# Two residual graph layers with edge max-aggregation and layer normalisation

A Trainium2 kernel in Tile, and a series of changes to it. Each change is traced through the code, then its result is given.

The kernel counting-sorts 100,352 padded edges by destination: one-hot matmuls build a histogram and running bucket positions, and indirect DMAs from GpSimd scatter 128 edge rows at a time into the DRAM buffer `rows`. `edges(r)` then runs three times. Each run gathers table rows in sorted order, adds the edge-feature product for `r > 0`, takes a segmented running maximum on VectorE along the 784 steps of each partition, and stores it to `S`, and a per-partition carry to `carry[r]`. For each of 49 node tiles, `best` gathers a segment's last row and its carry, after which `norm`, `project` and `to_table`, as the round needs them, help update the node state and the next table. Node state stays in SBUF in `x_sb` and `h_sb`; `const`, `node` and `early` stay allocated to the end, while the sorting pools close before `work` opens. Tile generates the semaphores from the recorded tile accesses.

## The reference

~~~python
import numpy as np
import jax
import jax.numpy as jnp
def _softmax(x, axis=-1):
    return jax.nn.softmax(x, axis=axis)
def _gelu(x):
    return jax.nn.gelu(x, approximate=True)
def _silu(x):
    return jax.nn.silu(x)
def _sigmoid(x):
    return jax.nn.sigmoid(x)
def _layernorm(x, axis=-1, eps=1e-05):
    m = jnp.mean(x, axis=axis, keepdims=True)
    v = jnp.var(x, axis=axis, keepdims=True)
    return (x - m) / jnp.sqrt(v + eps)
def _scatter_add(tgt, idx, src, axis=0):
    return tgt.at[idx].add(src)
def _segment_sum(src, seg, n):
    return jax.ops.segment_sum(src, seg, n)
kernel_name = 'mk_gnn_resnorm_d2_gnn_r16_6e7d3a'
def setup_inputs(seed: int=0):
    np.random.seed(seed)
    _w = jnp.asarray
    def _rec_inputs():
        import jax
        import jax.numpy as jnp
        _gk = jax.random.key(seed)
        x = -0.0006008 + 1.001 * jax.random.normal(jax.random.fold_in(_gk, 1), (6250, 256), jnp.float32)
        src = jax.random.randint(jax.random.fold_in(_gk, 2), (100000,), 0, 6250, jnp.int32)
        dst = jnp.minimum((6250 * jax.random.uniform(jax.random.fold_in(_gk, 3), (100000,)) ** 2.0).astype(jnp.int32), 99999)
        _o = jnp.argsort(dst, stable=True)
        src = src[_o]
        dst = dst[_o]
        edge_attr_64 = -9.77346e-05 + 0.999888 * jax.random.normal(jax.random.fold_in(_gk, 12), (100000, 64), jnp.float32)
        return (x, src, dst, edge_attr_64)
    x, src, dst, edge_attr_64 = _rec_inputs()
    def _L0_gnn_setup():
        import jax, jax.numpy as jnp
        import numpy as np
        N_NODES = 625
        N_EDGES = 20000
        D = 256
        key = jax.random.key(seed)
        k1, k2, k3, k4, k5 = jax.random.split(key, 5)
        x = jax.random.normal(k1, (N_NODES, D), dtype=jnp.float32)
        src = jax.random.randint(k2, (N_EDGES,), 0, N_NODES, dtype=jnp.int32)
        dst = jax.random.randint(k3, (N_EDGES,), 0, N_NODES, dtype=jnp.int32)
        s = 1.0 / np.sqrt(D)
        theta_w = jax.random.uniform(k4, (D, D), jnp.float32, -s, s)
        theta_b = jnp.zeros((D,), jnp.float32)
        phi_w = jax.random.uniform(k5, (D, D), jnp.float32, -s, s)
        phi_b = jnp.zeros((D,), jnp.float32)
        return {'x': x, 'src': src, 'dst': dst, 'theta_w': theta_w, 'theta_b': theta_b, 'phi_w': phi_w, 'phi_b': phi_b}
    _L0_gnn_all = _L0_gnn_setup()
    _L0_gnn_in = {k: v for k, v in _L0_gnn_all.items() if k in ('theta_w', 'theta_b', 'phi_w', 'phi_b')}
    del _L0_gnn_all
    def _L1_gnn_setup():
        import jax, jax.numpy as jnp
        import numpy as np
        N_NODES = 3125
        N_EDGES = 50000
        FEAT = 256
        EDIM = 64
        OUT = 256
        key = jax.random.key(seed)
        ks = jax.random.split(key, 12)
        s_in = 1.0 / np.sqrt(FEAT)
        s_u = 1.0 / np.sqrt(OUT + EDIM)
        s_ro = 1.0 / np.sqrt(OUT)
        return {'x': jax.random.normal(ks[0], (N_NODES, FEAT), jnp.float32), 'he': jax.random.normal(ks[1], (N_EDGES, EDIM), jnp.float32), 'src': jax.random.randint(ks[2], (N_EDGES,), 0, N_NODES, jnp.int32), 'dst': jax.random.randint(ks[3], (N_EDGES,), 0, N_NODES, jnp.int32), 'W_in': jax.random.normal(ks[4], (FEAT, OUT), jnp.float32) * s_in, 'b_in': jnp.zeros((OUT,), jnp.float32), 'W_u0': jax.random.normal(ks[5], (OUT + EDIM, OUT), jnp.float32) * s_u, 'b_u0': jnp.zeros((OUT,), jnp.float32), 'W_u1': jax.random.normal(ks[6], (OUT + EDIM, OUT), jnp.float32) * s_u, 'b_u1': jnp.zeros((OUT,), jnp.float32), 'W_ro': jax.random.normal(ks[7], (OUT, OUT), jnp.float32) * s_ro, 'b_ro': jnp.zeros((OUT,), jnp.float32)}
    _L1_gnn_all = _L1_gnn_setup()
    _L1_gnn_in = {k: v for k, v in _L1_gnn_all.items() if k in ('W_in', 'b_in', 'W_u0', 'b_u0', 'W_u1', 'b_u1', 'W_ro', 'b_ro')}
    del _L1_gnn_all
    return {'x': x, 'src': src, 'dst': dst, 'edge_attr_64': edge_attr_64, 'L0_gnn_theta_w': _L0_gnn_in['theta_w'], 'L0_gnn_theta_b': _L0_gnn_in['theta_b'], 'L0_gnn_phi_w': _L0_gnn_in['phi_w'], 'L0_gnn_phi_b': _L0_gnn_in['phi_b'], 'L1_gnn_W_in': _L1_gnn_in['W_in'], 'L1_gnn_b_in': _L1_gnn_in['b_in'], 'L1_gnn_W_u0': _L1_gnn_in['W_u0'], 'L1_gnn_b_u0': _L1_gnn_in['b_u0'], 'L1_gnn_W_u1': _L1_gnn_in['W_u1'], 'L1_gnn_b_u1': _L1_gnn_in['b_u1'], 'L1_gnn_W_ro': _L1_gnn_in['W_ro'], 'L1_gnn_b_ro': _L1_gnn_in['b_ro']}
def reference(x, src, dst, edge_attr_64, L0_gnn_theta_w, L0_gnn_theta_b, L0_gnn_phi_w, L0_gnn_phi_b, L1_gnn_W_in, L1_gnn_b_in, L1_gnn_W_u0, L1_gnn_b_u0, L1_gnn_W_u1, L1_gnn_b_u1, L1_gnn_W_ro, L1_gnn_b_ro):
    import jax
    import jax.numpy as jnp
    def _L0_gnn_ref(x, src, dst, theta_w, theta_b, phi_w, phi_b):
        import jax, jax.numpy as jnp
        import numpy as np
        N_NODES = 625
        N_EDGES = 20000
        D = 256
        x_src = x[src]
        x_dst = x[dst]
        theta_x = (x_dst - x_src) @ theta_w.T + theta_b
        phi_x = x_src @ phi_w.T + phi_b
        e = jax.nn.relu(theta_x + phi_x)
        out = jax.ops.segment_max(e, dst, num_segments=x.shape[0])
        return jnp.where(jnp.isfinite(out), out, 0.0)
    def _L1_gnn_ref(x, he, src, dst, W_in, b_in, W_u0, b_u0, W_u1, b_u1, W_ro, b_ro):
        import jax, jax.numpy as jnp
        import numpy as np
        N_NODES = 3125
        N_EDGES = 50000
        FEAT = 256
        EDIM = 64
        OUT = 256
        n = x.shape[0]
        hv = x @ W_in + b_in
        deg = jax.ops.segment_sum(jnp.ones_like(dst, jnp.float32), dst, num_segments=n)
        has_in = (deg > 0)[:, None]
        for W, b in ((W_u0, b_u0), (W_u1, b_u1)):
            m = jnp.concatenate([hv[src], he], axis=-1)
            m = jax.nn.relu(m @ W + b)
            msg = jax.ops.segment_max(m, dst, num_segments=n)
            hv = jnp.where(has_in, msg + hv, hv)
        return jax.nn.relu(hv @ W_ro + b_ro)
    x = _layernorm(x + _L0_gnn_ref(x, src, dst, L0_gnn_theta_w, L0_gnn_theta_b, L0_gnn_phi_w, L0_gnn_phi_b), axis=-1)
    x = _layernorm(x + _L1_gnn_ref(x, edge_attr_64, src, dst, L1_gnn_W_in, L1_gnn_b_in, L1_gnn_W_u0, L1_gnn_b_u0, L1_gnn_W_u1, L1_gnn_b_u1, L1_gnn_W_ro, L1_gnn_b_ro), axis=-1)
    return x
~~~

## The kernel

This version passes the check below.

~~~python
from contextlib import ExitStack
import concourse.bass as bass
import concourse.tile as tile
from concourse import mybir
from concourse._compat import with_exitstack
from concourse.ap import dram_disjoint_views
F32 = mybir.dt.float32
BF16 = mybir.dt.bfloat16
I32 = mybir.dt.int32
AF = mybir.ActivationFunctionType
OP = mybir.AluOpType
AX = mybir.AxisListType
PSUM = bass.MemoryType.PSUM
DRAM = bass.MemoryType.DRAM
P = 128
N = 6250
D = 256
DE = 64
E = 100000
NT = 49
K = 8
GE = P * K
NG = -(-E // GE)
EP = NG * GE
STEPS = EP // P
W = DE + 2
PAD = P * NT - 1
BIG = 1.7e38
EPS = 1e-5
@with_exitstack
def gnn_kernel(
    ctx: ExitStack, tc: tile.TileContext, x, xT, src, dst, he, th_wT, th_b, ph_wT, ph_b,
    w_in, b_in, w_u0, b_u0, w_u1, b_u1, w_ro, b_ro, out,
):
    nc = tc.nc
    const = ctx.enter_context(tc.tile_pool(name="const", bufs=1))
    node = ctx.enter_context(tc.tile_pool(name="node", bufs=1))
    dram = ctx.enter_context(tc.tile_pool(name="dram", bufs=1, space=DRAM))
    psum = ctx.enter_context(tc.tile_pool(name="psum", bufs=2, space=PSUM))
    jmp = const.tile([P, P], I32)
    nc.gpsimd.iota(jmp, pattern=[[1, P]], base=0, channel_multiplier=-1)
    ident = const.tile([P, P], F32)
    nc.vector.tensor_scalar(ident, jmp, 0.0, None, OP.is_equal)
    below = const.tile([P, P], F32)
    nc.vector.tensor_scalar(below, jmp, 0.0, None, OP.is_lt)
    above = const.tile([P, P], F32)
    nc.vector.tensor_scalar(above, jmp, 0.0, None, OP.is_gt)
    part_i = const.tile([P, 1], I32)
    nc.gpsimd.iota(part_i, pattern=[[0, 1]], base=0, channel_multiplier=1)
    part = const.tile([P, 1], F32)
    nc.vector.tensor_copy(part, part_i)
    col_i = const.tile([P, P], I32)
    nc.gpsimd.iota(col_i, pattern=[[1, P]], base=0, channel_multiplier=0)
    col = const.tile([P, P], BF16)
    nc.vector.tensor_copy(col, col_i)
    ones = const.tile([P, NT], F32)
    nc.vector.memset(ones, 1.0)
    eps = const.tile([P, 1], F32)
    nc.vector.memset(eps, EPS)
    low = const.tile([P, D], F32)
    nc.vector.memset(low, -BIG)
    rows = nc.dram_tensor("rows", [EP, W], F32, kind="Internal").ap()
    ways = dram_disjoint_views(rows, K)
    S = dram.tile([EP, D], F32, name="S")
    table = [dram.tile([N, D], F32, name=f"table{r}") for r in range(3)]
    carry = [dram.tile([P + 1, D], F32, name=f"carry{r}") for r in range(3)]
    for r in range(3):
        nc.scalar.dma_start(carry[r][P:P + 1, :], low[0:1, :])
    has = const.tile([P, NT], F32)
    end_i = const.tile([P, NT], I32)
    car_i = const.tile([P, NT], I32)
    lim = const.tile([P, STEPS], F32)
    lim2 = const.tile([P, P], F32)
    order = const.tile([P, STEPS, 2], I32)
    x_sb = node.tile([P, NT, D], F32)
    h_sb = node.tile([P, NT, D], F32)
    def height(t):
        return min(P, N - t * P)
    def broadcast(v, name):
        t = const.tile([P, D], F32, name=name)
        nc.scalar.dma_start(t, v.partition_broadcast(P))
        return t
    def weight(w, name):
        t = const.tile([P, 2, D], F32, name=name)
        nc.scalar.dma_start(t, w.rearrange("(k p) f -> p k f", p=P))
        return t
    tb = broadcast(th_b, "tb")
    pb = broadcast(ph_b, "pb")
    nc.vector.tensor_add(tb, tb, pb)
    bin_sb = broadcast(b_in, "bin_sb")
    bu = [broadcast(b_u0, "bu0"), broadcast(b_u1, "bu1")]
    bro = broadcast(b_ro, "bro")
    win_sb = weight(w_in, "win_sb")
    wu = [weight(w_u0[:D, :], "wu0"), weight(w_u1[:D, :], "wu1")]
    wro_sb = weight(w_ro, "wro_sb")
    thph = const.tile([P, 2, 2, D], F32)
    nc.scalar.dma_start(thph[:, :, 1, :], th_wT.rearrange("(k p) f -> p k f", p=P))
    nc.scalar.dma_start(thph[:, :, 0, :], ph_wT.rearrange("(k p) f -> p k f", p=P))
    nc.vector.tensor_sub(thph[:, :, 0, :], thph[:, :, 0, :], thph[:, :, 1, :])
    whe = []
    for r, w in enumerate((w_u0, w_u1)):
        t = const.tile([P, 2, D], F32, name=f"whe{r}")
        nc.vector.memset(t, 0.0)
        for s in range(2):
            nc.scalar.dma_start(t[s * DE:(s + 1) * DE, s, :], w[D:, :])
        whe.append(t)
    early = ctx.enter_context(tc.tile_pool(name="early", bufs=1))
    for t in range(NT):
        n = height(t)
        nc.scalar.dma_start(x_sb[:n, t, :], x[t * P:t * P + n, :])
        xt = early.tile([P, 2, P], F32, name="xt", bufs=2)
        nc.scalar.dma_start(xt[:, :, :n], xT.rearrange("(k p) n -> p k n", p=P)[:, :, t * P:t * P + n])
        ps = psum.tile([P, 512], F32, tag="c", name="ps0", bufs=4)
        for k in range(2):
            nc.tensor.matmul(ps[:n, :], xt[:, k, :n], thph[:, k].rearrange("p a f -> p (a f)"),
                             start=(k == 0), stop=(k == 1))
        g0 = early.tile([P, D], F32, name="g", bufs=2)
        nc.scalar.copy(g0[:n], ps[:n, :D])
        nc.vector.tensor_add(h_sb[:n, t, :], ps[:n, D:], tb[:n])
        nc.scalar.dma_start(table[0][t * P:t * P + n, :], g0[:n])
    with tc.tile_pool(name="sort1", bufs=1) as one, tc.tile_pool(name="sort", bufs=2) as pool:
        full = NG - 1
        rest = (E - full * GE) // K
        d_i = one.tile([P, NG, K], I32)
        s_i = one.tile([P, NG, K], I32)
        nc.vector.memset(d_i[:, full, :], PAD)
        nc.vector.memset(s_i[:, full, :], 0)
        for t, a in ((d_i, dst), (s_i, src)):
            nc.sync.dma_start(t[:, :full, :], a[:full * GE].rearrange("(g p j) -> p g j", p=P, j=K))
            nc.sync.dma_start(t[:rest, full, :], a[full * GE:].rearrange("(p j) -> p j", j=K))
        d_f = one.tile([P, NG * K], F32)
        nc.vector.tensor_copy(d_f, d_i.rearrange("p g j -> p (g j)"))
        bits = one.tile([P, NG * K], I32)
        lo = one.tile([P, NG * K], BF16)
        hi = one.tile([P, NG * K], BF16)
        nc.vector.tensor_scalar(bits, d_i.rearrange("p g j -> p (g j)"), P - 1, None, OP.bitwise_and)
        nc.vector.tensor_copy(lo, bits)
        nc.vector.tensor_scalar(bits, d_i.rearrange("p g j -> p (g j)"), 7, None, OP.arith_shift_right)
        nc.vector.tensor_copy(hi, bits)
        def one_hot(g):
            cut = slice(g * K, (g + 1) * K)
            ol = pool.tile([P, K, P], BF16, name="ol")
            nc.vector.tensor_tensor(ol, col.unsqueeze(1).to_broadcast([P, K, P]),
                                    lo[:, cut].unsqueeze(2).to_broadcast([P, K, P]), OP.is_equal)
            oh = pool.tile([P, K, NT], BF16, name="oh")
            nc.vector.tensor_tensor(oh, col[:, :NT].unsqueeze(1).to_broadcast([P, K, NT]),
                                    hi[:, cut].unsqueeze(2).to_broadcast([P, K, NT]), OP.is_equal)
            return ol, oh
        hist = psum.tile([P, 512], F32, tag="a", name="hist")
        for g in range(NG):
            ol, oh = one_hot(g)
            for j in range(K):
                nc.tensor.matmul(hist[:, :NT], ol[:, j, :], oh[:, j, :], start=(g == 0 and j == 0),
                                 stop=(g == NG - 1 and j == K - 1))
        cnt = one.tile([P, NT], F32)
        nc.vector.tensor_copy(cnt, hist[:, :NT])
        nc.vector.tensor_scalar(has, cnt, 0.0, None, OP.is_gt)
        incl = one.tile([P, NT], F32)
        nc.vector.tensor_tensor_scan(incl, ones, cnt, 0.0, OP.mult, OP.add)
        before = psum.tile([P, 512], F32, tag="a", name="before")
        nc.tensor.matmul(before[:, :1], above, incl[:, NT - 1:NT], start=True, stop=True)
        base0 = one.tile([P, 1], F32)
        nc.vector.tensor_copy(base0, before[:, :1])
        stop = one.tile([P, NT], F32)
        nc.vector.tensor_scalar(stop, incl, base0, None, OP.add)
        start = one.tile([P, NT], F32)
        nc.vector.tensor_sub(start, stop, cnt)
        end = one.tile([P, NT], F32)
        nc.vector.tensor_scalar(end, stop, -1.0, 0.0, OP.add, OP.max)
        nc.vector.tensor_copy(end_i, end)
        quot_i = one.tile([P, NT], I32)
        nc.vector.tensor_scalar(quot_i, end, 1.0 / STEPS, None, OP.mult)
        owner = one.tile([P, NT], F32)
        nc.vector.tensor_copy(owner, quot_i)
        fix = one.tile([P, NT], F32)
        over = one.tile([P, NT], F32)
        nc.vector.scalar_tensor_tensor(over, owner, float(STEPS), end, OP.mult, OP.subtract)
        nc.vector.tensor_scalar(fix, over, 0.0, None, OP.is_gt)
        nc.vector.tensor_sub(owner, owner, fix)
        nc.vector.scalar_tensor_tensor(over, owner, float(STEPS), end, OP.mult, OP.subtract)
        nc.vector.tensor_scalar(fix, over, -float(STEPS), None, OP.is_le)
        nc.vector.tensor_add(owner, owner, fix)
        cross = one.tile([P, NT], F32)
        nc.vector.scalar_tensor_tensor(cross, owner, float(STEPS), start, OP.mult, OP.is_gt)
        which = one.tile([P, NT], F32)
        nc.vector.scalar_tensor_tensor(which, owner, -1.0 - P, cross, OP.add, OP.mult)
        nc.vector.tensor_scalar(car_i, which, float(P), None, OP.add)
        T = pool.tile([P, K + 1, NT], F32, name="T")
        nc.vector.tensor_copy(T[:, 0, :], start)
        for g in range(NG):
            n = P if g < full else rest
            row = pool.tile([P, GE], I32, name="row")
            if g == full:
                nc.vector.memset(row, PAD)
            nc.sync.dma_start(row[:, :n * K], dst[g * GE:g * GE + n * K].partition_broadcast(P))
            line = pool.tile([P, K, W], F32, name="line", bufs=4)
            if g == full:
                nc.vector.memset(line[:, :, :DE], 0.0)
            nc.sync.dma_start(line[:n, :, :DE], he[g * GE:g * GE + n * K, :].rearrange("(p j) f -> p j f", j=K))
            line_i = line.bitcast(I32)
            nc.scalar.copy(line_i[:, :, DE], s_i[:, g, :])
            nc.scalar.copy(line_i[:, :, DE + 1], d_i[:, g, :])
            ol, oh = one_hot(g)
            row_lo = pool.tile([P, GE], I32, name="row_lo")
            nc.vector.tensor_scalar(row_lo, row, P - 1, None, OP.bitwise_and)
            olT = pool.tile([P, K, P], F32, name="olT")
            nc.vector.tensor_scalar(olT, row_lo.rearrange("p (q j) -> p j q", j=K), part, None, OP.is_equal)
            delta = psum.tile([P, 512], F32, tag="b", name="delta")
            for j in range(K):
                nc.tensor.matmul(delta[:, j * NT:(j + 1) * NT], ol[:, j, :], oh[:, j, :], start=True, stop=True)
            for j in range(K):
                nc.vector.tensor_add(T[:, j + 1, :], T[:, j, :], delta[:, j * NT:(j + 1) * NT])
            look = psum.tile([P, 512], F32, tag="c", name="look", bufs=4)
            for j in range(K):
                nc.tensor.matmul(look[:, j * NT:(j + 1) * NT], olT[:, j, :], T[:, j, :], start=True, stop=True)
            if g < full:
                T_next = pool.tile([P, K + 1, NT], F32, name="T")
                nc.vector.tensor_copy(T_next[:, 0, :], T[:, K, :])
                T = T_next
            rank = pool.tile([P, K], F32, name="rank")
            same = pool.tile([P, P], F32, name="same")
            row_q = row.rearrange("p (q j) -> p j q", j=K)
            for j in range(K):
                nc.vector.scalar_tensor_tensor(same, row_q[:, j, :], d_f[:, g * K + j:g * K + j + 1], below,
                                               OP.is_equal, OP.mult, accum_out=rank[:, j:j + 1])
            pick = pool.tile([P, K, NT], F32, name="pick")
            nc.vector.tensor_tensor(pick, look[:, :K * NT].rearrange("p (j t) -> p j t", j=K), oh, OP.mult)
            base = pool.tile([P, K], F32, name="base")
            nc.vector.tensor_reduce(base, pick, AX.X, OP.add)
            pos = pool.tile([P, K], I32, name="pos", bufs=4)
            nc.vector.tensor_add(pos, base, rank)
            for j in range(K):
                nc.gpsimd.indirect_dma_start(
                    out=ways[j], out_offset=bass.IndirectOffsetOnAxis(ap=pos[:, j:j + 1], axis=0),
                    in_=line[:, j, :], in_offset=None)
        rows_i = rows.bitcast(I32)
        nc.sync.dma_start(order, rows_i.rearrange("(p s) w -> p s w", p=P)[:, :, DE:])
        keep = one.tile([P, STEPS], F32)
        nc.vector.memset(keep[:, 0:1], 1.0)
        nc.vector.tensor_tensor(keep[:, 1:], order[:, 1:, 1], order[:, :STEPS - 1, 1], OP.is_equal)
        nc.vector.tensor_scalar(lim, keep, 2.0 * BIG, -BIG, OP.mult, OP.add)
        whole = one.tile([P, 1], F32)
        nc.vector.tensor_reduce(whole, keep, AX.X, OP.min)
        last = one.tile([P, 1], I32)
        nc.vector.memset(last, -1)
        nc.sync.dma_start(last[1:, :], rows_i.rearrange("(p s) w -> p s w", p=P)[:P - 1, STEPS - 1, DE + 1:])
        link = one.tile([P, 1], F32)
        nc.vector.tensor_tensor(link, last, order[:, 0, 1:2], OP.is_equal)
        nc.vector.tensor_mul(link, link, whole)
        nc.vector.tensor_scalar(link, link, 2.0 * BIG, -BIG, OP.mult, OP.add)
        link_p = psum.tile([P, 512], F32, tag="a", name="link_p")
        nc.tensor.transpose(link_p[:, :P], link.to_broadcast([P, P]), ident)
        nc.vector.tensor_copy(lim2, link_p[:, :P])
    work = ctx.enter_context(tc.tile_pool(name="work", bufs=2))
    def edges(r):
        S_v = S.rearrange("(p s) f -> p s f", p=P)
        R_v = rows.rearrange("(p s) w -> p s w", p=P)
        prev = None
        for c in range(STEPS // K):
            run = work.tile([P, K, D], F32, name="run", bufs=5)
            for j in range(K):
                s = c * K + j
                nc.gpsimd.indirect_dma_start(
                    out=run[:, j, :], out_offset=None, in_=table[r],
                    in_offset=bass.IndirectOffsetOnAxis(ap=order[:, s, 0:1], axis=0))
            if r > 0:
                hr = work.tile([P, K, DE], F32, name="hr", bufs=3)
                nc.scalar.dma_start(hr, R_v[:, c * K:(c + 1) * K, :DE])
                hp = psum.tile([P, 512], F32, tag="a", name="hp")
                for q in range(K // 2):
                    nc.tensor.transpose(hp[:, q * P:(q + 1) * P], hr[:, 2 * q:2 * q + 2, :].rearrange("p s f -> p (s f)"), ident)
                hT = work.tile([P, K // 2, P], F32, name="hT")
                nc.scalar.copy(hT.rearrange("p q e -> p (q e)"), hp)
                for q in range(K // 2):
                    ps = psum.tile([P, 512], F32, tag="c", name="psh", bufs=4)
                    nc.tensor.matmul(ps, hT[:, q, :], whe[r - 1].rearrange("p s f -> p (s f)"),
                                     start=True, stop=True)
                    two = run[:, 2 * q:2 * q + 2, :].rearrange("p s f -> p (s f)")
                    nc.vector.tensor_add(two, two, ps)
            for j in range(K):
                s = c * K + j
                if s:
                    nc.vector.scalar_tensor_tensor(run[:, j, :], prev, lim[:, s:s + 1], run[:, j, :],
                                                   OP.min, OP.max)
                prev = run[:, j, :]
            nc.sync.dma_start(S_v[:, c * K:(c + 1) * K, :], run)
        lp = psum.tile([P, 512], F32, tag="b", name="lp")
        for k in range(2):
            nc.tensor.transpose(lp[:, k * P:(k + 1) * P], prev[:, k * P:(k + 1) * P], ident)
        cT = work.tile([P, 2, P], F32, name="cT")
        for k in range(2):
            nc.vector.tensor_tensor_scan(cT[:, k, :], lim2, lp[:, k * P:(k + 1) * P], -BIG, OP.min, OP.max)
        cp = psum.tile([P, 512], F32, tag="b", name="cp")
        for k in range(2):
            nc.tensor.transpose(cp[:, k * P:(k + 1) * P], cT[:, k, :], ident)
        cs = work.tile([P, D], F32, name="cs")
        nc.vector.tensor_copy(cs, cp[:, :D])
        nc.sync.dma_start(carry[r][:P, :], cs)
    def best(r, t, n):
        m = work.tile([P, D], F32, name="m", bufs=3)
        nc.gpsimd.indirect_dma_start(out=m[:n], out_offset=None, in_=S,
                                     in_offset=bass.IndirectOffsetOnAxis(ap=end_i[:n, t:t + 1], axis=0))
        v = work.tile([P, D], F32, name="v", bufs=3)
        nc.gpsimd.indirect_dma_start(out=v[:n], out_offset=None, in_=carry[r],
                                     in_offset=bass.IndirectOffsetOnAxis(ap=car_i[:n, t:t + 1], axis=0))
        nc.vector.tensor_max(m[:n], m[:n], v[:n])
        return m
    def norm(dest, a, n):
        st = work.tile([P, nc.vector.BN_STATS_DIM], F32, name="st")
        nc.vector.bn_stats(st[:n], a)
        mv = work.tile([P, nc.vector.BN_AGGR_DIM], F32, name="mv")
        nc.vector.bn_aggr(mv[:n], st[:n])
        sd = work.tile([P, 1], F32, name="sd")
        nc.scalar.activation(sd[:n], mv[:n, 1:2], AF.Sqrt, bias=eps[:n])
        rs = work.tile([P, 1], F32, name="rs")
        nc.vector.reciprocal(rs[:n], sd[:n])
        nc.vector.tensor_scalar(dest, a, mv[:n, 0:1], rs[:n], OP.subtract, OP.mult)
    def project(a, n, w):
        tp = psum.tile([P, 512], F32, tag="b", name="tp")
        for k in range(2):
            nc.tensor.transpose(tp[:, k * P:k * P + n], a[:, k * P:(k + 1) * P], ident[:n, :n])
        aT = work.tile([P, 2, P], F32, name="aT", bufs=3)
        nc.scalar.copy(aT[:, :, :n], tp[:, :2 * P].rearrange("p (k e) -> p k e", k=2)[:, :, :n])
        ps = psum.tile([P, 512], F32, tag="c", name="psp", bufs=4)
        for k in range(2):
            nc.tensor.matmul(ps[:n, :D], aT[:, k, :n], w[:, k, :], start=(k == 0), stop=(k == 1))
        return ps[:n, :D]
    def to_table(r, t, n):
        ps = project(h_sb[:n, t, :], n, wu[r - 1])
        g1 = work.tile([P, D], F32, name="g", bufs=3)
        nc.vector.tensor_add(g1[:n], ps, bu[r - 1][:n])
        nc.scalar.dma_start(table[r][t * P:t * P + n, :], g1[:n])
    edges(0)
    for t in range(NT):
        n = height(t)
        m = best(0, t, n)
        nc.vector.tensor_add(m[:n], m[:n], h_sb[:n, t, :])
        nc.vector.tensor_scalar(m[:n], m[:n], 0.0, has[:n, t:t + 1], OP.max, OP.mult)
        nc.vector.tensor_add(m[:n], m[:n], x_sb[:n, t, :])
        norm(x_sb[:n, t, :], m[:n], n)
        ps = project(x_sb[:n, t, :], n, win_sb)
        nc.vector.tensor_add(h_sb[:n, t, :], ps, bin_sb[:n])
        to_table(1, t, n)
    for r in (1, 2):
        edges(r)
        for t in range(NT):
            n = height(t)
            m = best(r, t, n)
            nc.vector.tensor_scalar(m[:n], m[:n], 0.0, has[:n, t:t + 1], OP.max, OP.mult)
            nc.vector.tensor_add(h_sb[:n, t, :], h_sb[:n, t, :], m[:n])
            if r == 1:
                to_table(2, t, n)
            else:
                ps = project(h_sb[:n, t, :], n, wro_sb)
                o = work.tile([P, D], F32, name="g", bufs=3)
                nc.vector.tensor_add(o[:n], ps, bro[:n])
                nc.vector.scalar_tensor_tensor(o[:n], o[:n], 0.0, x_sb[:n, t, :], OP.max, OP.add)
                y = work.tile([P, D], F32, name="y")
                norm(y[:n], o[:n], n)
                nc.sync.dma_start(out[t * P:t * P + n, :], y[:n])
def kernel(x, src, dst, edge_attr_64, L0_gnn_theta_w, L0_gnn_theta_b, L0_gnn_phi_w, L0_gnn_phi_b,
           L1_gnn_W_in, L1_gnn_b_in, L1_gnn_W_u0, L1_gnn_b_u0, L1_gnn_W_u1, L1_gnn_b_u1,
           L1_gnn_W_ro, L1_gnn_b_ro):
    import numpy as np
    import concourse.bacc as bacc
    from concourse.bass_utils import run_bass_kernel_spmd
    given = [
        ("x", x), ("xT", np.asarray(x).T), ("src", src), ("dst", dst), ("he", edge_attr_64),
        ("theta_wT", np.asarray(L0_gnn_theta_w).T), ("theta_b", L0_gnn_theta_b),
        ("phi_wT", np.asarray(L0_gnn_phi_w).T), ("phi_b", L0_gnn_phi_b),
        ("W_in", L1_gnn_W_in), ("b_in", L1_gnn_b_in), ("W_u0", L1_gnn_W_u0), ("b_u0", L1_gnn_b_u0),
        ("W_u1", L1_gnn_W_u1), ("b_u1", L1_gnn_b_u1), ("W_ro", L1_gnn_W_ro), ("b_ro", L1_gnn_b_ro),
    ]
    nc = bacc.Bacc("TRN2", target_bir_lowering=False, num_devices=1)
    arrays, args = {}, []
    for name, a in given:
        a = np.ascontiguousarray(a)
        arrays[f"in_{name}"] = a
        args.append(nc.dram_tensor(f"in_{name}", a.shape, mybir.dt.from_np(a.dtype), kind="ExternalInput").ap())
    args.append(nc.dram_tensor("out", (N, D), F32, kind="ExternalOutput").ap())
    with tile.TileContext(nc) as tc:
        gnn_kernel(tc, *args)
    r = run_bass_kernel_spmd(nc, [arrays], core_ids=[0])
    return r.results[0]["out"]
~~~

## The check

Each version is built for the chip and then run in the instruction-level simulator with its race detector on. The run must end, and the outputs must be finite and agree with the reference within bounds. A version can fail by a data race (a PSUM bank conflict among them), a semaphore race, a deadlock, NaN or inf, wrong values, a read of memory that it has not written, or a refusal by the build. The simulator fills memory that was never written with NaN and refuses most reads of bytes that still belong to an earlier tile. Tile gives a tile its slot at its first write; tiles of one tag take their slots in the order in which the code first writes them, while other ready work may be reordered; a deadlock over slots is found when the kernel is built.

## Change 1, to the kernel above

~~~diff
--- before.py
+++ after.py
@@ -3,7 +3,6 @@
 import concourse.tile as tile
 from concourse import mybir
 from concourse._compat import with_exitstack
-from concourse.ap import dram_disjoint_views
 F32 = mybir.dt.float32
 BF16 = mybir.dt.bfloat16
 I32 = mybir.dt.int32
@@ -59,8 +58,7 @@
     nc.vector.memset(eps, EPS)
     low = const.tile([P, D], F32)
     nc.vector.memset(low, -BIG)
-    rows = nc.dram_tensor("rows", [EP, W], F32, kind="Internal").ap()
-    ways = dram_disjoint_views(rows, K)
+    rows = dram.tile([EP, W], F32, name="rows")
     S = dram.tile([EP, D], F32, name="S")
     table = [dram.tile([N, D], F32, name=f"table{r}") for r in range(3)]
     carry = [dram.tile([P + 1, D], F32, name=f"carry{r}") for r in range(3)]
@@ -230,9 +228,11 @@
             pos = pool.tile([P, K], I32, name="pos", bufs=4)
             nc.vector.tensor_add(pos, base, rank)
             for j in range(K):
-                nc.gpsimd.indirect_dma_start(
-                    out=ways[j], out_offset=bass.IndirectOffsetOnAxis(ap=pos[:, j:j + 1], axis=0),
+                st = nc.gpsimd.indirect_dma_start(
+                    out=rows, out_offset=bass.IndirectOffsetOnAxis(ap=pos[:, j:j + 1], axis=0),
                     in_=line[:, j, :], in_offset=None)
+                tc.declare_no_dep(st.ins, group="scatter", reason="positions are a permutation")
+                tc.add_to_no_dep_group("scatter", st.ins)
         rows_i = rows.bitcast(I32)
         nc.sync.dma_start(order, rows_i.rearrange("(p s) w -> p s w", p=P)[:, :, DE:])
         keep = one.tile([P, STEPS], F32)
~~~

The change makes `rows` a `dram` pool tile, replaces the `ways` views with scatters into the whole of `rows`, and puts these scatters in a no-dependency group. Two things are to be checked: whether every load of `rows` into `order`, `last` and `hr` still waits for all the scatters, and whether the scatters left unordered write distinct rows, `pos` being a permutation.

`rows` is now one tile of the `dram` pool, so Tile records every access to it. The 98 × 8 = 784 scatters write it, and `declare_no_dep` with `group="scatter"` removes edges only between a scatter and that group's members. The loads into `order`, `last` and `hr` never join the group. The declaration itself removes none of their read-after-write edges, so each is likely still ordered after the scatters. Writers of `line` and `pos` are outside the group too, so slot reuse stays ordered.

The Trainium skill's page "DMA: Bandwidth & Descriptors" says that nothing orders DMAs across the 16 engines, so unordered scatters must write different rows. `pos` adds `base` and `rank`. `base` is the bucket start plus all equal destinations in earlier columns, since `T[:, j + 1, :]` adds `delta`. `rank` counts equal destinations on lower partitions of the same column, through `below`. Two edges therefore never share a position. 784 × 128 = 100,352 = `EP` positions fill every row once, padding edges included, and the counts are exact in fp32.

Verdict: it passes the check.

Result: the version passed the check.

## Change 2, on top of change 1

~~~diff
--- before.py
+++ after.py
@@ -3,6 +3,7 @@
 import concourse.tile as tile
 from concourse import mybir
 from concourse._compat import with_exitstack
+from concourse.ap import dram_disjoint_views
 F32 = mybir.dt.float32
 BF16 = mybir.dt.bfloat16
 I32 = mybir.dt.int32
@@ -297,10 +298,10 @@
         nc.vector.tensor_copy(cs, cp[:, :D])
         nc.sync.dma_start(carry[r][:P, :], cs)
     def best(r, t, n):
-        m = work.tile([P, D], F32, name="m", bufs=3)
+        m = work.tile([P, D], F32, name="m", bufs=4)
         nc.gpsimd.indirect_dma_start(out=m[:n], out_offset=None, in_=S,
                                      in_offset=bass.IndirectOffsetOnAxis(ap=end_i[:n, t:t + 1], axis=0))
-        v = work.tile([P, D], F32, name="v", bufs=3)
+        v = work.tile([P, D], F32, name="v", bufs=4)
         nc.gpsimd.indirect_dma_start(out=v[:n], out_offset=None, in_=carry[r],
                                      in_offset=bass.IndirectOffsetOnAxis(ap=car_i[:n, t:t + 1], axis=0))
         nc.vector.tensor_max(m[:n], m[:n], v[:n])
~~~

The change imports `dram_disjoint_views` without using it and gives the gather tiles `m` and `v` in `best` four slots each instead of three. Two things are to be checked: whether the enlarged `work` pool fits in SBUF beside `const`, `node` and `early`, and whether the gathers into `m` and `v` stay ordered with the writes of `S` and `carry[r]` in `edges`.

`work` opens while `const`, `node` and `early` are still held. `x_sb` and `h_sb` take 49 KiB per partition each, 98 in all. `const` takes 36.41: `order` 6.13, `lim` 3.06, weights with `thph` and `whe` 16, seven `[P, D]` rows 7, the rest 4.22. `early` takes 4. Together this is 138.41 KiB; `rows` lies in DRAM and adds nothing.

In `work`, `run` takes 40 KiB, `hr` 6, `hT` 4, `cT` and `cs` 4, `aT` 3, `g` 3, `y` 2 and the small tiles of `norm` 0.25. `m` and `v` at four slots take 8, which makes 70.25. The sum is 208.66 KiB. The Trainium skill's page "SBUF — State Buffer" leaves about 208 KiB: 224 active less 16 of descriptor scratch. The pool has no place.

`S` and `carry[r]` are `dram` tiles, so Tile orders the gathers after the stores in `edges` whatever the slot count, and the import is unused. The build stops at the allocation of `work`.

Verdict: the build refuses it.

Result: the version was refused by the build.

~~~text
ValueError: Not enough space for pool "work" with 70.25 kb per partition, max_allocated=0 in MemoryType.SB. There was 69.4375 kb per partition left
  Pool allocated at kernel.py:255
  line 383, in kernel: gnn_kernel(tc, *args)
~~~

## Change 3, to the kernel above

~~~diff
--- before.py
+++ after.py
@@ -297,10 +297,10 @@
         nc.vector.tensor_copy(cs, cp[:, :D])
         nc.sync.dma_start(carry[r][:P, :], cs)
     def best(r, t, n):
-        m = work.tile([P, D], F32, name="m", bufs=3)
+        m = work.tile([P, D], F32, name="m", bufs=4)
         nc.gpsimd.indirect_dma_start(out=m[:n], out_offset=None, in_=S,
                                      in_offset=bass.IndirectOffsetOnAxis(ap=end_i[:n, t:t + 1], axis=0))
-        v = work.tile([P, D], F32, name="v", bufs=3)
+        v = work.tile([P, D], F32, name="v", bufs=4)
         nc.gpsimd.indirect_dma_start(out=v[:n], out_offset=None, in_=carry[r],
                                      in_offset=bass.IndirectOffsetOnAxis(ap=car_i[:n, t:t + 1], axis=0))
         nc.vector.tensor_max(m[:n], m[:n], v[:n])
~~~

The change gives the tiles `m` and `v` in `best` four slots each instead of three. Two things are to be checked: whether each gather into a slot of `m` or `v` waits for the last access to that slot's earlier tile, and whether the `work` pool with two more `[P, D]` slots fits in the SBUF that `const`, `node` and `early` leave.

`best` runs 49 times after each of three `edges` calls. With four slots, the gather into `m` or `v` for one call takes the slot of the call four earlier. The earlier `v` is last read by `tensor_max`. The earlier `m` is last read by the final `tensor_scalar` of `norm`, or by the `tensor_add` into `h_sb`. Tile's release of a tile depends on all its accessors, so the new gather waits for that read. This place holds.

The slots themselves cost space. `m` and `v` are `[P, D]` fp32, 1 KiB per partition a slot, so eight slots take 8 KiB. The other tags of `work` are `run` 5 × 8, `hr` 3 × 2, `hT` 2 × 2, `cT` and `cs` 2 each, `aT` and `g` 3 each, `y` 2 and small tiles 0.25: 62.25 KiB. `work` needs 70.25 KiB.

`const` holds 36.41 KiB, `node` 98 and `early` 4, together 138.41. Of 208 KiB usable (224 less 16 of DMA scratch) at most 69.59 remain. The pool `work` cannot be allocated.

Verdict: the build refuses it.

Result: the version was refused by the build.

~~~text
ValueError: Not enough space for pool "work" with 70.25 kb per partition, max_allocated=0 in MemoryType.SB. There was 69.4375 kb per partition left
  Pool allocated at kernel.py:254
  line 382, in kernel: gnn_kernel(tc, *args)
~~~

## Change 4, to the kernel above

~~~diff
--- before.py
+++ after.py
@@ -264,11 +264,11 @@
                     out=run[:, j, :], out_offset=None, in_=table[r],
                     in_offset=bass.IndirectOffsetOnAxis(ap=order[:, s, 0:1], axis=0))
             if r > 0:
-                hr = work.tile([P, K, DE], F32, name="hr", bufs=3)
-                nc.scalar.dma_start(hr, R_v[:, c * K:(c + 1) * K, :DE])
+                hr = work.tile([P, K, W], F32, name="hr", bufs=3)
+                nc.scalar.dma_start(hr, R_v[:, c * K:(c + 1) * K, :])
                 hp = psum.tile([P, 512], F32, tag="a", name="hp")
                 for q in range(K // 2):
-                    nc.tensor.transpose(hp[:, q * P:(q + 1) * P], hr[:, 2 * q:2 * q + 2, :].rearrange("p s f -> p (s f)"), ident)
+                    nc.tensor.transpose(hp[:, q * P:(q + 1) * P], hr[:, 2 * q:2 * q + 2, :DE], ident)
                 hT = work.tile([P, K // 2, P], F32, name="hT")
                 nc.scalar.copy(hT.rearrange("p q e -> p (q e)"), hp)
                 for q in range(K // 2):
~~~

The change loads whole rows of `rows`, index words included, into a wider `hr`, and transposes a strided slice of it. Two things are to be checked: whether `hr[:, 2 * q:2 * q + 2, :DE]` is accepted by `nc.tensor.transpose` and yields the row order that `whe` expects, and whether the three wider `hr` slots fit in SBUF with the rest of `work`.

`nc.tensor.transpose` is a matmul computing `in.T @ identity`, as the Trainium skill's page "TensorE: Matmul & The Clock Gate" has it, so the transposed data is `lhsT`, the stationary operand. That operand must be a `[K, M]` pattern: partitions and one free dimension. `hr` now has rows of `W` = 66 words. The slice `hr[:, 2 * q:2 * q + 2, :DE]` takes 64 words, skips two and takes 64 more, so its free part is two rows at step 66 and 64 words at step 1.

With 64-word rows those two dimensions would be a single run of 128. Here 66 is not 64, so they cannot merge, and the operand keeps two free dimensions. The element order, edge then feature, does match the `s * DE` blocks of `whe`, but the operand is not legal and the build stops at this transpose.

The space is not at fault: `hr` grows to 3 × 2,112 bytes, `work` to 68.44 KiB, and with 138.41 KiB for `const`, `node` and `early` the total is 206.84 of 208 KiB.

Verdict: the build refuses it.

Result: the version was refused by the build.

~~~text
AssertionError: matmul: the stationary operand (lhsT) lowers to [[528, 128], [66, 2], [1, 64]], which must be a [K, M] pattern with exactly one free dimension (got 3 dims including the partition dim); slice or rearrange lhsT so its free dims merge (the compiler back end: "RHS AP can only have one free dimension")
  line 382, in kernel: gnn_kernel(tc, *args)
  line 345, in gnn_kernel: edges(r)
  line 271, in edges: nc.tensor.transpose(hp[:, q * P:(q + 1) * P], hr[:, 2 * q:2 * q + 2, :DE], ident)
~~~

## Change 5, to the kernel above

~~~diff
--- before.py
+++ after.py
@@ -297,10 +297,10 @@
         nc.vector.tensor_copy(cs, cp[:, :D])
         nc.sync.dma_start(carry[r][:P, :], cs)
     def best(r, t, n):
-        m = work.tile([P, D], F32, name="m", bufs=3)
+        m = work.tile([P, D], F32, name="m", bufs=4)
         nc.gpsimd.indirect_dma_start(out=m[:n], out_offset=None, in_=S,
                                      in_offset=bass.IndirectOffsetOnAxis(ap=end_i[:n, t:t + 1], axis=0))
-        v = work.tile([P, D], F32, name="v", bufs=3)
+        v = work.tile([P, D], F32, name="v", bufs=4)
         nc.gpsimd.indirect_dma_start(out=v[:n], out_offset=None, in_=carry[r],
                                      in_offset=bass.IndirectOffsetOnAxis(ap=car_i[:n, t:t + 1], axis=0))
         nc.vector.tensor_max(m[:n], m[:n], v[:n])
@@ -355,7 +355,7 @@
                 o = work.tile([P, D], F32, name="g", bufs=3)
                 nc.vector.tensor_add(o[:n], ps, bro[:n])
                 nc.vector.scalar_tensor_tensor(o[:n], o[:n], 0.0, x_sb[:n, t, :], OP.max, OP.add)
-                y = work.tile([P, D], F32, name="y")
+                y = work.tile([P, D], F32, name="y", bufs=3)
                 norm(y[:n], o[:n], n)
                 nc.sync.dma_start(out[t * P:t * P + n, :], y[:n])
 def kernel(x, src, dst, edge_attr_64, L0_gnn_theta_w, L0_gnn_theta_b, L0_gnn_phi_w, L0_gnn_phi_b,
~~~

The change raises `m` and `v` in `best` from three slots to four, and the output tile `y` from two to three. Two things are to be checked: whether each store of `y[:n]` to `out` is finished before its slot is rewritten, and whether the three added `[P, D]` slots of `work` fit in SBUF beside `const`, `node` and `early`.

`norm(y[:n], o[:n], n)` writes `y` with its last `tensor_scalar`, and `nc.sync.dma_start(out[t * P:t * P + n, :], y[:n])` reads it. The store is an accessor of the tile, and Tile releases a slot only after all accessors are done. With three slots, the write for node tile `t` waits for the store of tile `t - 3` to complete. The order holds.

The added slots are `[P, D]` fp32, 1 KiB per partition each. `work` then holds `run` 40 KiB, `hr` 6, `hT` 4, `cT` 2, `cs` 2, `m` 4, `v` 4, `aT` 3, `g` 3, `y` 3 and the four small tiles of `norm` 0.25, which is 71.25 KiB.

When `work` opens, `sort1` and `sort` are closed, but `const` with 36.41 KiB, `node` with 98 and `early` with 4 remain, 138.41 together. The sum is 209.66 KiB, while 224 KiB less 16 of DMA-descriptor scratch leaves 208. The allocation of the pool `work` fails before any instruction is scheduled.

Verdict: the build refuses it.

Result: the version was refused by the build.

~~~text
ValueError: Not enough space for pool "work" with 71.25 kb per partition, max_allocated=0 in MemoryType.SB. There was 69.4375 kb per partition left
  Pool allocated at kernel.py:254
  line 382, in kernel: gnn_kernel(tc, *args)
~~~

## Change 6, to the kernel above

~~~diff
--- before.py
+++ after.py
@@ -355,7 +355,7 @@
                 o = work.tile([P, D], F32, name="g", bufs=3)
                 nc.vector.tensor_add(o[:n], ps, bro[:n])
                 nc.vector.scalar_tensor_tensor(o[:n], o[:n], 0.0, x_sb[:n, t, :], OP.max, OP.add)
-                y = work.tile([P, D], F32, name="y")
+                y = work.tile([P, D], F32, name="y", bufs=3)
                 norm(y[:n], o[:n], n)
                 nc.sync.dma_start(out[t * P:t * P + n, :], y[:n])
 def kernel(x, src, dst, edge_attr_64, L0_gnn_theta_w, L0_gnn_theta_b, L0_gnn_phi_w, L0_gnn_phi_b,
~~~

The change gives the output tile `y` three slots in `work` instead of two. Two things are to be checked: whether `work` with one more `[P, D]` slot fits in the SBUF left by `const`, `node` and `early`, and whether `norm` writes a slot of `y` only after the store to `out` from that slot's earlier tile has completed.

Each `[P, D]` fp32 slot takes 1 KiB per partition. With three slots `y` takes 3 KiB. The other tags of `work` are `run` 40, `hr` 6, `hT` 4, `cT` and `cs` 4, `m` and `v` 6, `aT` 3, `g` 3 and the four small tiles of `norm` 0.25. The pool needs 69.25 KiB. Beside it stand `const` with 36.41, `node` with two arrays of 49, and `early` with 4, together 138.41; `sort1` and `sort` are already closed. The sum is 207.66 KiB, below the 208 KiB that 224 less 16 of DMA scratch gives. `work` fits.

The last `tensor_scalar` of `norm` is the only write to a `y` tile, and the store to `out` on `nc.sync` is its only read. Of the 49 tiles, tile `t` takes the slot of tile `t - 3`. Tile's release of that earlier tile depends on its store, whose semaphore must reach its full count, so VectorE writes only after the data has been moved. Each store waits for its own `norm` in turn, and no operand changes.

Verdict: it passes the check.

Result: the version passed the check.
